# A change to a kernel

A Trainium2 kernel in raw Bass. Each change is traced through the code before it is run; then its result is given, and at the end why.

## The inputs

The reference program's inputs, by name, type and shape:

~~~text
L0_attn_x: float32 [8, 1024, 128]
L0_attn_ln_gamma: float32 [128]
L0_attn_ln_beta: float32 [128]
L0_attn_phazor_re: float32 [128]
L0_attn_phazor_im: float32 [128]
L0_attn_phazor_init_re: float32 [128]
L0_attn_phazor_init_im: float32 [128]
L0_attn_last_conv_re: float32 [128]
L0_attn_last_conv_im: float32 [128]
L0_attn_w1: float32 [128, 512]
L0_attn_b1: float32 [512]
L0_attn_w2: float32 [512, 128]
L0_attn_b2: float32 [128]
L0_ffn_router_w: float32 [8, 128]
L0_ffn_w1: float32 [8, 256, 128]
L0_ffn_b1: float32 [8, 256]
L0_ffn_w2: float32 [8, 128, 256]
L0_ffn_b2: float32 [8, 128]
~~~

## The kernel

This version passes the check below. Parts that the changes do not touch are left out, as marked.

~~~python
import concourse.bass as bass
from concourse import mybir
from contextlib import ExitStack
BATCHES, LENGTH, D = 8, 1024, 128
FF = 512
EXPERTS, EF = 8, 256
TILE = 128
TPB = LENGTH // TILE
TOKENS = BATCHES * LENGTH
HALF = 512
FC = FF // 128
EC = EF // 128
EPS = 1e-5
(GAMMA, BETA, P_RE, P_IM, INIT_RE, INIT_IM, LAST_RE, LAST_IM) = range(8)
B1 = 8
MB1 = B1 + FC
MB2 = MB1 + EXPERTS * EC
COLS = MB2 + EXPERTS
EXP_HALVINGS = 7
EXP_DEGREE = 10
EXP_LARGEST = 104.0
LARGE = 3.0e38
STEP = 32
POWERS = 10
SPARE = 8
PAIRS = [(a, b) for a in range(EXPERTS) for b in range(a + 1, EXPERTS)]
NP = len(PAIRS)
ROW = 272
REGION = TOKENS + TILE
ZERO_ROW = NP * REGION
PACK = 11
GROUP = 4
NOWHERE = 2 * ZERO_ROW
R_RES, R_PA, R_PB, R_ID = D, 2 * D, 2 * D + 1, 2 * D + 2
EARLY_BATCHES = 6
EARLY = (EARLY_BATCHES * LENGTH - NP * (TILE - 1)) // TILE
TILES = (TOKENS + NP * (TILE - 1)) // TILE
SKIPPED = 1 << 16
ROWBUFS = 3
INS = 8
OUTS = 4
RING = 4
def block_moe_kernel(nc, x, cols, w1, w2, b2, router, mw1, mw2, out):
# ... lines 44 to 48 left out
    ALU = mybir.AluOpType
    ACT = mybir.ActivationFunctionType
    AX = mybir.AxisListType.X
# ... lines 52 to 54 left out
    with ctx, nc.allow_low_precision(reason="counts of at most 64 are whole in bf16"):
        def sb(name, shape, dt=f32):
            return ctx.enter_context(nc.sbuf_tensor(name, shape, dt))
        def sem(name):
            return ctx.enter_context(nc.semaphore(name))
# ... lines 60 to 68 left out
        ident = sb("ident", [128, 128])
        h_hi = sb("h_hi", [128, LENGTH], f32r)
        h_lo = sb("h_lo", [128, LENGTH], f32r)
        mw1_c = sb("mw1_c", [128, EXPERTS * EF])
        mw2_sb = sb("mw2_sb", [128, EXPERTS * EC * D])
        b2_all = sb("b2_all", [128, EXPERTS * EF])
        work = sb("work", [128, 18, LENGTH])
        def slot(k):
            return work[:, k, :]
        def tiled(ap):
            return ap.rearrange("p (j d) -> p j d", d=D)
        in_re, in_im, out_re, out_im = slot(0), slot(1), slot(2), slot(3)
        hn, xn = tiled(slot(4)), tiled(slot(5))
        u, vr, vi = slot(6), slot(7), slot(8)
        x1, h2 = [tiled(slot(9)), tiled(slot(13))], tiled(slot(10))
        silu = [slot(11), slot(12)]
        xm_t = slot(14)
        w1_sb, w1_g = work[:, 15, 0:FF], work[:, 15, FF:2 * FF]
        mw1_sb = work[:, 16:18, :].rearrange("p a b -> p (a b)")
        diag = work[:, 9:11, :].rearrange("p a b -> p (a b)")
        diag2 = slot(11)
        ring = [mw1_sb[:, k * 2 * EF:(k + 1) * 2 * EF] for k in range(RING)]
        b2_rows, b2_lo = work[0:2, 12, 0:HALF], work[0:2, 12, HALF:LENGTH]
        b2_hi = h_hi[0:2, 0:HALF]
        b2_first = work[0:2, 13, 0:HALF]
        rows = [sb(f"rows{q}", [128, TPB, ROW]) for q in range(ROWBUFS)]
        mag = sb("mag", [128, 7])
        abs_p, decay_factor = mag[:, 3:4], mag[:, 6:7]
        inv_abs = sb("inv_abs", [128, 1])
        start_v = sb("start_v", [128, 4])
        neg_init_re = sb("neg_init_re", [128, 1])
        yk = sb("yk", [128, EXP_DEGREE])
        zz = sb("zz", [128, POWERS, 2])
        sq = sb("sq", [128, 4])
        low_high = sb("low_high", [128, 2, 2, STEP])
        prod = sb("prod", [128, 4, 2, STEP])
        stats0 = sb("stats0", [128, TPB, 6])
        stats1 = sb("stats1", [128, TPB, 6])
        stats2 = sb("stats2", [128, TPB, 6])
        mom0 = [sb(f"mom0{q}", [128, TPB, 2]) for q in range(2)]
        mom1 = sb("mom1", [128, TPB, 2])
        mom2 = sb("mom2", [128, TPB, 2])
        half_pow = sb("half_pow", [128, TPB])
# ... lines 112 to 139 left out
        before = [sb(f"before{q}", [128, NP], bf16) for q in range(2)]
# ... lines 141 to 193 left out
        sorted_dram = nc.dram_tensor("sorted_rows", (NP * REGION + TILE, ROW), f32, kind="Internal").ap()
        def bank(name, k=1):
            return ctx.enter_context(nc.psum_tensor(name, [128, k * HALF], f32))
# ... lines 197 to 217 left out
        s_vc = sem("vector_const_order")
# ... lines 219 to 225 left out
        s_tab = sem("tables_ready")
        s_wsplit = sem("weights_split")
        s_aw = sem("scalar_weight_order")
        s_whi = sem("weights_high")
# ... lines 230 to 232 left out
        s_fold = sem("bias_folded")
        s_folded = sem("folded_weights_ready")
        s_po = sem("pool_order")
        s_vo = sem("vector_order")
# ... lines 237 to 241 left out
        s_u = sem("u_ready")
        s_ui = sem("u_im_ready")
        s_vi = sem("v_im_ready")
        s_ti = sem("out_im_ready")
        s_conv = sem("conv_ready")
        s_t2 = sem("conv_turned")
# ... lines 248 to 251 left out
        s_t3 = sem("h2_turned")
        s_hi = sem("h_hi_ready")
# ... lines 254 to 290 left out
        LAST = BATCHES - 1
        def after(eng, semaphore, count):
            if count > 0:
                eng.wait_ge(semaphore, count)
        def batch_of(t, b):
            return t[:, b * TPB:(b + 1) * TPB, :]
        def tile_of(t, b, j):
            return t[:, b * TPB + j, :]
        def half(ap, h):
            return ap[:, h * HALF:(h + 1) * HALF]
        fast = [low_high[:, m, 0:1, :].to_broadcast([128, STEP, STEP]) for m in range(2)]
        slow = [low_high[:, m, 1, :].unsqueeze(2).to_broadcast([128, STEP, STEP]) for m in range(2)]
        def grid(ap):
            return ap.rearrange("p (h l) -> p h l", l=STEP)
        def live(b):
            return 0 <= b <= LAST
        def live_tile(s):
            return 0 <= s < TILES
        def xm_of(b):
            return rows[b % ROWBUFS][:, :, 0:D]
        def x2_of(b):
            return rows[b % ROWBUFS][:, :, R_RES:R_RES + D]
# ... lines 313 to 328 left out
        def both_experts(packed):
            at = (EXPERTS - 1) * EF
            return packed & at, (packed >> PACK) & at
        def tile_range(stage):
            return (0, EARLY) if stage == 0 else (EARLY, TILES)
# ... lines 334 to 373 left out
        def _(pool):
            g = nc.gpsimd
            made, ordered = [0], [0]
            def link(ins):
                made[0] += 1
                ins.then_inc(s_pc, 1)
                pool.wait_ge(s_pc, made[0])
            def then(ins):
                ins.then_inc(s_po, 1)
                ordered[0] += 1
                pool.wait_ge(s_po, ordered[0])
            g.memset(half_pow[:, :], 0.5)
            g.memset(neg_half[:, :], -0.5)
# ... lines 387 to 390 left out
            g.affine_select(out=ident[:, :], in_=ident[:, :], compare_op=ALU.not_equal, fill=1.0, base=0,
                            pattern=[[-1, 128]], channel_multiplier=1).then_inc(s_ident, 1)
            pool.wait_ge(s_par, 16)
            link(g.tensor_tensor(mag[:, 0:2], par[:, P_RE:P_RE + 2], par[:, P_RE:P_RE + 2], ALU.mult))
            link(g.tensor_tensor(mag[:, 2:3], mag[:, 0:1], mag[:, 1:2], ALU.add))
# ... lines 396 to 399 left out
            g.memset(ones_f[:, :], 1.0).then_inc(s_flat, 1)
            def decay():
                pool.wait_ge(s_mag, 1)
                y, q = mag[:, 4:5], mag[:, 5:6]
                link(g.tensor_scalar(y, abs_p, EXP_LARGEST, None, ALU.min))
# ... lines 405 to 412 left out
                for _ in range(EXP_HALVINGS):
                    link(g.tensor_scalar(q, q, 2.0, q, ALU.add, ALU.mult))
                g.tensor_scalar(decay_factor, q, 1.0, None, ALU.add).then_inc(s_decay, 1)
            def sort_constants():
                g.memset(strict[:, :], 1.0)
                g.memset(ones_b[:, :], 1.0)
                g.memset(first_n[:, :], 0.0)
                for q in range(ROWBUFS):
                    g.memset(rows[q][:, :, R_ID + 1:], 0.0)
                g.iota(token[:, :], [[TILE, BATCHES * TPB]], base=0, channel_multiplier=1)
                g.iota(spill_i[:, :], [[TILE, NP]], base=TILE, channel_multiplier=0)
                g.iota(all_i[:, :], [[TOKENS, NP]], base=0, channel_multiplier=0)
                g.memset(zeros[:, :], 0.0).then_inc(s_zeros, 1)
                g.iota(thr_i[:, :], [[TILE, BATCHES * TPB]], base=TILE, channel_multiplier=0)
                g.iota(slot_i[:, :], [[1, TILES]], base=0, channel_multiplier=0)
                g.iota(row_i[:, :], [[TILE, TILES]], base=TILE, channel_multiplier=-1)
                g.iota(base_i[:, :], [[0, 1]], base=TILE - NOWHERE, channel_multiplier=REGION)
                link(g.iota(pair_i[:, :], [[0, 1]], base=0, channel_multiplier=1))
                link(g.affine_select(out=strict[:, :], in_=strict[:, :], compare_op=ALU.is_gt, fill=0.0, base=0,
                                     pattern=[[1, 128]], channel_multiplier=-1))
                g.tensor_copy(strict_b[:, :], strict[:, :])
                g.tensor_copy(region_b[:, 0, :], all_i[:, :])
                g.tensor_copy(region_b[:, 1, :], spill_i[:, :])
                g.tensor_copy(thr[:, :], thr_i[:, :])
                g.tensor_copy(slot_n[:, :], slot_i[:, :])
                g.tensor_scalar(first_n[0:1, :], slot_i[0:1, :], float(TILE), float(NOWHERE), ALU.mult, ALU.add)
                g.tensor_copy(row_n[:, :], row_i[:, :])
                g.tensor_copy(base_t[:, :], base_i[:, :])
                g.tensor_copy(pair_t[:, :], pair_i[:, :]).then_inc(s_const, 1)
            def x0_scales(b):
                pool.wait_ge(s_x0m, b + 1)
                after(pool, s_sc0, b)
                after(pool, s_hn, b - 1)
                after(pool, s_xn, b - 1)
                var = mom0[b % 2][:, :, 1]
                g.tensor_tensor(var_eps[:, 0, :], var, eps[:, :], ALU.add)
                g.tensor_tensor(tmp[:, 2, :], mom0[b % 2][:, :, 0], neg_one[:, :], ALU.mult)
                then(g.tensor_scalar(var_eps[:, 1, :], var, 1.0 + EPS, EPS * EPS, ALU.mult, ALU.add))
                then(g.tensor_tensor(scale0[b % 2][:, :, :].rearrange("p a b -> p (a b)"),
                                     var_eps[:, :, :].rearrange("p a b -> p (a b)"), neg_half[:, :], ALU.pow))
                g.tensor_tensor(shift0[b % 2][:, :, :], tmp[:, 2:3, :].to_broadcast([128, 2, TPB]), scale0[b % 2][:, :, :],
                                ALU.mult).then_inc(s_sc0, 1)
            def x1_scales(b):
                pool.wait_ge(s_x1m, b + 1)
                after(pool, s_h2, b)
                g.tensor_tensor(tmp[:, 0, :], mom1[:, :, 0], neg_one[:, :], ALU.mult)
                then(g.tensor_tensor(tmp[:, 1, :], mom1[:, :, 1], eps[:, :], ALU.add))
                then(g.tensor_tensor(scale1[:, :], tmp[:, 1, :], neg_half[:, 0:TPB], ALU.pow))
                g.tensor_tensor(shift1[:, :], tmp[:, 0, :], scale1[:, :], ALU.mult).then_inc(s_sc1, 1)
            def x2_scales(b):
                pool.wait_ge(s_x2m, b + 1)
                after(pool, s_xm, b)
                g.tensor_tensor(tmp[:, 6, :], mom2[:, :, 0], neg_one[:, :], ALU.mult)
                then(g.tensor_tensor(tmp[:, 7, :], mom2[:, :, 1], eps[:, :], ALU.add))
                then(g.tensor_tensor(scale2[:, :], tmp[:, 7, :], neg_half[:, 0:TPB], ALU.pow))
                g.tensor_tensor(shift2[:, :], tmp[:, 6, :], scale2[:, :], ALU.mult).then_inc(s_sc2, 1)
            def sort_rows(b, tiles):
                if tiles[0] == 0:
                    pool.wait_ge(s_pos, b + 1)
                    pool.wait_ge(s_prob, b + 1)
                    pool.wait_ge(s_xm, b + 1)
                for j in tiles:
                    g.indirect_dma_start(sorted_dram, bass.IndirectOffsetOnAxis(pos[b % 2][:, j:j + 1], 0),
                                         rows[b % ROWBUFS][:, j, :], None).then_inc(s_sort[b], 16)
            def iteration(i):
                b0, b1, b2, b3, chosen_b = i - 1, i + 1, i + 2, i + 3, i - 2
                if live(b1):
                    x1_scales(b1)
                if live(b0):
                    x2_scales(b0)
                if live(b3):
                    x0_scales(b3)
                if live(chosen_b):
                    sort_rows(chosen_b, range(TPB))
            decay()
            x0_scales(0)
            x0_scales(1)
            sort_constants()
            x1_scales(0)
            x0_scales(2)
            for i in range(LAST + 1):
                iteration(i)
            def store(s):
                pool.wait_ge(s_o, s + 1)
                k = s % OUTS
                g.indirect_dma_start(out_rows, bass.IndirectOffsetOnAxis(out_id[k][:, :], 0), result[k][:, :], None,
                                     bounds_check=TOKENS - 1, oob_is_err=False).then_inc(s_put[k], 16)
            x2_scales(LAST)
            for s in range(TILES + 1):
                if live_tile(s - 1):
                    store(s - 1)
                if Tail.positions_sixth <= s < Tail.positions_sixth + 4:
                    k = 2 * (s - Tail.positions_sixth)
                    sort_rows(LAST - 1, range(k, k + 2))
                if Tail.positions < s <= Tail.positions + TPB:
                    k = s - Tail.positions - 1
                    sort_rows(LAST, range(k, k + 1))
        @block.scalar
        def _(a):
            s_ = nc.scalar
            a.wait_ge(s_par, 16)
            def load_table(function, k):
                s_.activation(spare_a[:, k:k + 1], par[:, BETA:BETA + 1], function)
            load_table(ACT.Silu, 0)
            def silu_act(b, c):
                for h in range(2):
                    k = b * 2 * FC + 2 * c + h
                    a.wait_ge(s_up, k + 1)
                    after(a, s_dn, b * FC + (c - 1))
                    s_.activation(half(silu[c % 2], h), up_p[k % 3][:, :], ACT.Silu, bias=b1_all[:, c:c + 1])\
                        .then_inc(s_silu, 1)
            def conv_input(b):
                a.wait_ge(s_t1, b + 1)
                after(a, s_ui, b)
                s_.activation(u, turn_p[:, :], ACT.Identity, bias=par[:, BETA:BETA + 1],
                              scale=par[:, GAMMA:GAMMA + 1]).then_inc(s_u, 1)
            def x1_norm(b):
                a.wait_ge(s_sc1, b + 1)
                after(a, s_t3, b)
                for j in range(TPB):
                    last = s_.activation(h2[:, j, :], x1[b % 2][:, j, :], ACT.Identity, bias=shift1[:, j:j + 1],
                                         scale=scale1[:, j:j + 1])
                last.then_inc(s_h2, 1)
            def high(b):
                a.wait_ge(s_t3, b + 1)
                after(a, s_up, b * 2 * FC)
                s_.activation(h_hi[:, :], turn_p[:, :], ACT.Copy).then_inc(s_hi, 1)
            def x0_norm(b):
                a.wait_ge(s_sc0, b + 1)
                after(a, s_t1, b)
                for j in range(TPB):
                    last = s_.activation(hn[:, j, :], tile_of(resid, b, j), ACT.Identity,
                                         bias=shift0[b % 2][:, 1, j:j + 1], scale=scale0[b % 2][:, 1, j:j + 1])
                last.then_inc(s_hn, 1)
            def x0_plain_norm(b):
                after(a, s_x1, b)
                for j in range(TPB):
                    last = s_.activation(xn[:, j, :], tile_of(resid, b, j), ACT.Identity,
                                         bias=shift0[b % 2][:, 0, j:j + 1], scale=scale0[b % 2][:, 0, j:j + 1])
                last.then_inc(s_xn, 1)
            def x2_norm(b):
                a.wait_ge(s_sc2, b + 1)
                for j in range(TPB):
                    last = s_.activation(xm_of(b)[:, j, :], x2_of(b)[:, j, :], ACT.Identity, bias=shift2[:, j:j + 1],
                                         scale=scale2[:, j:j + 1])
                last.then_inc(s_xm, 1)
            def xm_copy(b):
                a.wait_ge(s_t4, b + 1)
                after(a, s_rt, b)
                s_.activation(xm_t, turn_p[:, :], ACT.Copy).then_inc(s_xmt, 1)
            def probabilities(b):
                q = rows[b % ROWBUFS]
                a.wait_ge(s_gap, b + 1)
                s_.activation(th[:, :, :], gap[:, :, :], ACT.Tanh).then_inc(s_tanh, 1)
                a.wait_ge(s_tanh, b + 1)
                s_.activation(q[:, :, R_PA:R_PA + 1], th[:, :, :], ACT.Identity, bias=half_pow[:, 0:1], scale=0.5)
                s_.activation(q[:, :, R_PB:R_PB + 1], th[:, :, :], ACT.Identity, bias=half_pow[:, 0:1], scale=-0.5)\
                    .then_inc(s_prob, 1)
            def iteration(i):
                b0, b1, b2, b3, chosen_b = i - 1, i + 1, i + 2, i + 3, i - 2
                if live(i):
                    silu_act(i, 0)
                    silu_act(i, 1)
                if live(b2):
                    conv_input(b2)
                if live(b1):
                    x1_norm(b1)
                if live(i):
                    silu_act(i, 2)
                if live(chosen_b):
                    probabilities(chosen_b)
                if live(b0):
                    x2_norm(b0)
                    xm_copy(b0)
                if live(i):
                    silu_act(i, 3)
                if live(b1):
                    high(b1)
                if live(b2):
                    x0_plain_norm(b2)
                if live(b3):
                    x0_norm(b3)
            def bias_diagonals():
                a.wait_ge(s_flat, 1)
                s_.activation(centre_f[:, :], ident[:, :], ACT.Identity, bias=neg_mean[:, :])
                for k in range(EXPERTS * EC):
                    s_.activation(diag[:, k * 128:(k + 1) * 128], ident[:, :], ACT.Copy,
                                  scale=par[:, MB1 + k:MB1 + k + 1])
                for e in range(EXPERTS):
                    last = s_.activation(diag2[:, e * D:(e + 1) * D], ident[:, :], ACT.Copy,
                                         scale=par[:, MB2 + e:MB2 + e + 1])
                last.then_inc(s_diag, 1)
            def folded_copies():
                for k in range(4):
                    a.wait_ge(s_fold, k + 1)
                    s_.activation(half(mw1_c, k), (up_p + [route_p])[k][:, :], ACT.Copy).then_inc(s_folded, 1)
                for k in range(2):
                    a.wait_ge(s_fold, 4 + k + 1)
                    rows_of = b2_all[:, k * 4 * EF:(k + 1) * 4 * EF].rearrange("p (e f) -> p e f", f=EF)
                    s_.activation(rows_of[:, :, 0:D], up_p[k][:, :].rearrange("p (e d) -> p e d", d=D), ACT.Copy)\
                        .then_inc(s_folded, 1)
# ... lines 614 to 625 left out
            s_.activation(in_re, out_re, ACT.Copy, scale=par[:, INIT_RE:INIT_RE + 1])
            s_.activation(vi, out_re, ACT.Copy, scale=par[:, INIT_IM:INIT_IM + 1]).then_inc(s_ire, 1)
            x0_norm(1)
            x0_plain_norm(0)
# ... lines 630 to 639 left out
            def x_copy(s):
                a.wait_ge(s_xt, s + 1)
                after(a, s_mid, s - 1)
                s_.activation(xt[s % 2][:, :], xt_p, ACT.Identity, bias=one_col[:, :]).then_inc(s_xs, 1)
            def gelu(s):
                a.wait_ge(s_mid, s + 1)
                after(a, s_y, s - 1)
                s_.activation(hid_t[s % 2][:, :], mid_p[s % 2][:, :], ACT.Gelu).then_inc(s_gelu, 1)
            def weights(s):
                if s == 0:
                    a.wait_ge(s_table, 1)
                    a.wait_ge(s_folded, 4)
                if s == EARLY:
                    a.wait_ge(s_table, 2)
                if s % GROUP == 0:
                    n = min(GROUP, TILES - s)
                    a.load(packed_a[s // GROUP % 2][0:n], table[32:33, s:s + n])
                at = both_experts(a.snap(packed_a[s // GROUP % 2][s % GROUP]))
                after(a, s_mid, s - RING + 1)
                for k in range(2):
                    last = s_.activation(ring[s % RING][:, k * EF:(k + 1) * EF], mw1_c[:, bass.ds(at[k], EF)], ACT.Copy)
                last.then_inc(s_rw, 1)
# ... lines 662 to 677 left out
        def _(pe):
            t = nc.tensor
            def turned(src, done):
                for j in range(TPB):
                    last = t.transpose(turn_p[:, j * TILE:(j + 1) * TILE], src(j), ident[:, :])
                last.then_inc(done, 1)
            def mlp_up(b, c):
                if c == 0:
                    pe.wait_ge(s_lo, b + 1)
                k = slice(c * 128, (c + 1) * 128)
                for h in range(2):
                    n = b * 2 * FC + 2 * c + h
                    after(pe, s_silu, n - 2)
                    dst = up_p[n % 3][:, :]
                    t.matmul(dst, w1_hi[:, k], half(h_lo, h), start=True, stop=False)
                    t.matmul(dst, w1_hi[:, k], half(h_hi, h), start=False, stop=False)
                    t.matmul(dst, w1_lo[:, k], half(h_hi, h), start=False, stop=True).then_inc(s_up, 1)
# ... lines 695 to 708 left out
            def conv_turn(b):
                pe.wait_ge(s_conv, b + 1)
                if b == 0:
                    pe.wait_ge(s_u, 2)
                after(pe, s_lo, b)
                turned(lambda j: vi[:, j * TILE:(j + 1) * TILE], s_t2)
            def hn_turn(b):
                pe.wait_ge(s_hn, b + 1)
                if b == 1:
                    pe.wait_ge(s_u, 1)
                else:
                    after(pe, s_x1, b)
                turned(lambda j: hn[:, j, :], s_t1)
            def h2_turn(b):
                pe.wait_ge(s_h2, b + 1)
                if live(b + 1):
                    pe.wait_ge(s_u, b + 2)
                after(pe, s_xmt, b - 1)
                turned(lambda j: h2[:, j, :], s_t3)
            def xm_turn(b):
                pe.wait_ge(s_xm, b + 1)
                if live(b + 3):
                    pe.wait_ge(s_u, b + 4)
                if b == LAST:
                    pe.wait_ge(s_table, 1)
                turned(lambda j: xm_of(b)[:, j, :], s_t4)
            def route(b):
                pe.wait_ge(s_xmt, b + 1)
                after(pe, s_pos, b)
                for j in range(TPB):
                    last = t.matmul(logit_p[:, j, :], xm_t[:, j * TILE:(j + 1) * TILE], router_sb[:, :],
                                    start=True, stop=True)
                last.then_inc(s_rt, 1)
# ... lines 742 to 758 left out
            def tile_counts(stage):
                b = EARLY_BATCHES if stage == 0 else BATCHES
                pe.wait_ge(s_chosen, b)
                if stage == 0:
                    pe.wait_ge(s_xmt, b - 1)
                else:
                    pe.wait_ge(s_xmt, BATCHES)
                t.matmul(count_p, before[b % 2][:, :], ones_b[:, 0:1], start=True, stop=True)\
                    .then_inc(s_tc, 1)
            def tile_sums(stage):
                pe.wait_ge(s_tn, stage + 1)
                t.matmul(sum_p, strict[0:NP, 0:NP], n_tiles[:, :], start=True, stop=True).then_inc(s_ts, 1)
            def tile_facts(stage):
                pe.wait_ge(s_tf, stage + 1)
                n = tile_range(stage)[1] - tile_range(stage)[0]
                t.matmul(fact_p[:, 0:n], facts[:, :], inside[:, 0:n], start=True, stop=True)
                t.matmul(valid_p[:, 0:n], valid_b[:, :], inside[:, 0:n], start=True, stop=True).then_inc(s_tp, 1)
            def iteration(i):
                b0, b1, b2, chosen_b = i - 1, i + 1, i + 2, i - 2
                early = i == 0
                if early:
                    mlp_up(i, 0)
                if live(b1):
                    conv_turn(b1)
                if live(i):
                    if not early:
                        mlp_up(i, 0)
                    mlp_up(i, 1)
                if live(b2):
                    hn_turn(b2)
                if live(i):
                    mlp_down(i, 0)
                    mlp_up(i, 2)
                if live(chosen_b):
                    place(chosen_b)
                    if chosen_b == EARLY_BATCHES - 1:
                        tile_counts(0)
                if live(i):
                    mlp_down(i, 1)
                    if chosen_b == EARLY_BATCHES - 1:
                        tile_sums(0)
                if live(b0):
                    if chosen_b == EARLY_BATCHES - 1:
                        tile_facts(0)
                        pe.wait_ge(s_table, 1)
                    xm_turn(b0)
                if live(i):
                    mlp_up(i, 3)
                if live(b1):
                    h2_turn(b1)
                if live(i):
                    mlp_down(i, 2)
                if live(b0):
                    route(b0)
                if live(i):
                    mlp_down(i, 3)
# ... lines 815 to 824 left out
            for k in range(4):
                dst = (up_p + [route_p])[k][:, :]
                t.matmul(dst, centre_f[:, :], half(mw1_sb, k), start=True, stop=False)
                t.matmul(dst, mean_f[:, :], half(diag, k), start=False, stop=True).then_inc(s_fold, 1)
            hn_turn(1)
            for k in range(2):
                pe.wait_ge(s_folded, k + 1)
                t.matmul(up_p[k][:, :], ones_f[:, :], half(diag2, k), start=True, stop=True).then_inc(s_fold, 1)
            conv_turn(0)
            h2_turn(0)
            pe.wait_ge(s_wsplit, 1)
            pe.wait_ge(s_b1, 1)
            pe.wait_ge(s_folded, 6)
            for i in range(0, LAST + 1):
                iteration(i)
            def tile_up(s):
                pe.wait_ge(s_xs, s + 1)
                pe.wait_ge(s_rw, s + 1)
                if s < 2:
                    pe.wait_ge(s_silu, BATCHES * 2 * FC)
                after(pe, s_gelu, s - 1)
                for c in range(2 * EC):
                    last = t.matmul(mid_p[s % 2][:, c * TILE:(c + 1) * TILE], ring[s % RING][:, c * 128:(c + 1) * 128],
                                    xt[s % 2][:, :], start=True, stop=True)
                last.then_inc(s_mid, 1)
            def tile_turn(s):
                pe.wait_ge(s_in[s % INS], 16 * (s // INS + 1))
                if s == 0:
                    pe.wait_ge(s_x2, BATCHES)
                after(pe, s_xs, s)
                t.transpose(xt_p, tin[s % INS][:, 0:D], ident[:, :]).then_inc(s_xt, 1)
            def tile_down(s, a_at, b_at):
                pe.wait_ge(s_gelu, s + 1)
                after(pe, s_o, s - 1)
                for c in range(2 * EC):
                    e = c // EC
                    at = (a_at, b_at)[e] + (c % EC) * D
                    last = t.matmul(y_p[s % 2][:, e * D:(e + 1) * D], hid_t[s % 2][:, c * 128:(c + 1) * 128],
                                    mw2_sb[:, bass.ds(at, D)], start=c % EC == 0, stop=c % EC == EC - 1,
                                    skip_group_check=True)
                last.then_inc(s_y, 1)
            def experts_of(s):
                if s == 0:
                    pe.wait_ge(s_table, 1)
                if s == EARLY:
                    pe.wait_ge(s_table, 2)
                if s % GROUP == 0:
                    n = min(GROUP, TILES - s)
                    pe.load(packed_pe[s // GROUP % 2][0:n], table[32:33, s:s + n])
                return both_experts(pe.snap(packed_pe[s // GROUP % 2][s % GROUP]))
# ... lines 875 to 901 left out
        def _(v):
            d = nc.vector
            made, taken, ordered, chose, tabled = [0], [0], [0], [0], [0]
            def link(ins, meanwhile=None):
                made[0] += 1
                ins.then_inc(s_vc, 1)
                if meanwhile is not None:
                    meanwhile()
                v.wait_ge(s_vc, made[0])
            def mark(ins):
                ins.then_inc(s_vo, 1)
                ordered[0] += 1
                return ordered[0]
            def then(ins):
                v.wait_ge(s_vo, mark(ins))
            def chain(ins):
                ins.then_inc(s_tv, 1)
                chose[0] += 1
                v.wait_ge(s_tv, chose[0])
            def chain_t(ins):
                ins.then_inc(s_tv2, 1)
                tabled[0] += 1
                v.wait_ge(s_tv2, tabled[0])
            def take_wait():
                taken[0] += 1
                k = taken[0] % SPARE
                d.memset(spare_v[:, k:k + 1], 0.0)
            def statistics(src, stats, tiles=range(TPB)):
                take_wait()
                for j in tiles:
                    last = d.bn_stats(stats[:, j, :], src(j))
                return last
            def aggregates(stats, mom, done):
                take_wait()
                for j in range(TPB):
                    last = d.bn_aggr(mom[:, j, :], stats[:, j, :])
                last.then_inc(done, 1)
            def moments(src, stats, mom, done):
                then(statistics(src, stats))
                aggregates(stats, mom, done)
            def x2_sum(b):
                v.wait_ge(s_dn, (b + 1) * FC)
                if live(b - ROWBUFS):
                    v.wait_ge(s_sort[b - ROWBUFS], 16 * TPB)
                d.tensor_tensor(x2_of(b), tiled(down_p[:, :]), batch_of(resid, b), ALU.add).then_inc(s_x2, 1)
            def x2_stats(b):
                v.wait_ge(s_x2, b + 1)
                after(v, s_sc2, b)
                moments(lambda j: x2_of(b)[:, j, :], stats2, mom2, s_x2m)
            def x1_sum(b):
                v.wait_ge(s_t2, b + 1)
                v.wait_ge(s_xn, b + 1)
                after(v, s_h2, b - 1)
                if b == 0:
                    v.wait_ge(s_fold, 4)
                d.tensor_tensor(x1[b % 2], xn, tiled(turn_p[:, :]), ALU.add).then_inc(s_x1, 1)
                v.wait_ge(s_x1, b + 1)
                after(v, s_sc1, b)
                moments(lambda j: x1[b % 2][:, j, :], stats1, mom1, s_x1m)
            def x_statistics(b):
                v.wait_ge(s_x, b * 16 + 16)
                after(v, s_x0m, b)
                return mark(statistics(lambda j: tile_of(resid, b, j), stats0))
            def x_moments(b, counted):
                v.wait_ge(s_vo, counted)
                after(v, s_sc0, b - 1)
                aggregates(stats0, mom0[b % 2], s_x0m)
            def rotate_re(b):
                v.wait_ge(s_u, b + 1)
                after(v, s_conv, b)
                return mark(d.tensor_tensor(vr, u, in_re, ALU.mult))
            def rotate_im(b):
                after(v, s_t2, b)
                d.tensor_tensor(vi, u, in_im, ALU.mult).then_inc(s_ui, 1)
            def scans(b, rotated):
                decay = decay_factor.to_broadcast([128, LENGTH])
                v.wait_ge(s_vo, rotated)
                then(d.tensor_tensor_scan(vr, decay, vr, start_v[:, 0:1], ALU.mult, ALU.add))
                v.wait_ge(s_ui, b + 1)
                d.tensor_tensor_scan(vi, decay, vi, start_v[:, 1:2], ALU.mult, ALU.add).then_inc(s_vi, 1)
                then(d.tensor_tensor(vr, vr, out_re, ALU.mult))
                v.wait_ge(s_vi, b + 1)
                d.tensor_tensor(vi, vi, out_im, ALU.mult).then_inc(s_ti, 1)
            def convolution(b):
                v.wait_ge(s_ti, b + 1)
                d.tensor_tensor(vi, vr, vi, ALU.subtract).then_inc(s_conv, 1)
            def low(b):
                v.wait_ge(s_hi, b + 1)
                d.tensor_tensor(h_lo[:, :], turn_p[:, :], h_hi[:, :].bitcast(f32), ALU.subtract).then_inc(s_lo, 1)
            def wide(ap, n=EXPERTS):
                return ap.to_broadcast([128, TPB, n])
            def choose(b):
                v.wait_ge(s_rt, b + 1)
                chain(d.tensor_reduce(best[:, :, :], logit_p, AX, ALU.max))
                chain(d.tensor_tensor(scored[:, :, :], logit_p, wide(best[:, :, :]), ALU.is_equal))
                chain(d.tensor_tensor(scored[:, :, :], scored[:, :, :], wide(order[:, :, :]), ALU.mult))
                chain(d.tensor_reduce(pick1[:, :, :], scored[:, :, :], AX, ALU.max))
                chain(d.tensor_tensor(first[:, :, :], scored[:, :, :], wide(pick1[:, :, :]), ALU.is_equal))
                chain(d.scalar_tensor_tensor(out=masked[:, :, :], in0=first[:, :, :], scalar=-LARGE, in1=logit_p,
                                             op0=ALU.mult, op1=ALU.add))
                chain(d.tensor_reduce(runner[:, :, :], masked[:, :, :], AX, ALU.max))
# ... lines 1003 to 1014 left out
                if b == 0:
                    d.tensor_copy(before[1][:, :], in_batch[:, :]).then_inc(s_chosen, 1)
                else:
                    if b == LAST:
                        v.wait_ge(s_tc, 1)
                    d.tensor_tensor(before[(b + 1) % 2][:, :], before[b % 2][:, :], in_batch[:, :], ALU.add)\
                        .then_inc(s_chosen, 1)
            def positions(b):
                v.wait_ge(s_place, b + 1)
                chain(d.tensor_tensor(placed[:, :, :], place_p, chosen[:, :, :], ALU.mult))
                d.tensor_copy(rows[b % ROWBUFS][:, :, R_ID:R_ID + 1].bitcast(u32), batch_of2(token, b))
                if live(b - 2):
                    v.wait_ge(s_sort[b - 2], 16 * TPB)
                d.tensor_reduce(pos[b % 2][:, :].unsqueeze(2), placed[:, :, :], AX, ALU.add).then_inc(s_pos, 1)
            def batch_of2(ap, b):
                return ap[:, b * TPB:(b + 1) * TPB].unsqueeze(2)
            def pair_facts():
                v.wait_ge(s_const, 1)
                chain_t(d.tensor_scalar(run_cmp[:, :], run_start[:, :], pair_t[:, :], None, ALU.is_le))
                d.tensor_reduce(ab_sum[:, 0:1], run_cmp[:, :], AX, ALU.add)
                chain_t(d.tensor_tensor(run_cmp[:, :], run_cmp[:, :], run_weight[:, :], ALU.mult))
                chain_t(d.tensor_reduce(ab_sum[:, 1:2], run_cmp[:, :], AX, ALU.add))
                chain_t(d.tensor_tensor(ab_sum[:, 1:2], ab_sum[:, 1:2], pair_t[:, :], ALU.add))
                chain_t(d.tensor_scalar(ab_sum[:, 1:2], ab_sum[:, 1:2], float(EF << PACK), float(EF << PACK),
                                        ALU.mult, ALU.add))
                d.scalar_tensor_tensor(out=facts[:, 32:33], in0=ab_sum[:, 0:1], scalar=float(EF), in1=ab_sum[:, 1:2],
                                       op0=ALU.mult, op1=ALU.add)
            def tile_numbers(stage):
                v.wait_ge(s_tc, stage + 1)
                chain_t(d.tensor_copy(cnt[:, :], count_p))
                chain_t(d.tensor_scalar(reached[:, :], thr[:, :], 0.0 if stage == 0 else 1.0 - TILE, cnt[:, :],
                                        ALU.add, ALU.is_le))
                if stage == 0:
                    d.tensor_reduce(n_tiles[:, :], reached[:, :], AX, ALU.add).then_inc(s_tn, 1)
                else:
                    chain_t(d.tensor_reduce(n_tiles[:, :], reached[:, :], AX, ALU.add))
                    d.tensor_tensor(n_tiles[:, :], n_tiles[:, :], used[:, :], ALU.subtract).then_inc(s_tn, 1)
                v.wait_ge(s_tn, stage + 1)
            def tile_windows(stage):
                n = tile_range(stage)[1] - tile_range(stage)[0]
                v.wait_ge(s_ts, stage + 1)
                chain_t(d.tensor_copy(low_n[:, :], sum_p))
                if stage == 0:
                    chain_t(d.tensor_scalar(used[:, :], low_n[:, :], -1.0, float(EARLY), ALU.mult, ALU.add))
                    chain_t(d.tensor_scalar(used[:, :], used[:, :], 0.0, n_tiles[:, :], ALU.max, ALU.min))
                    chain_t(d.tensor_scalar(shift_n[:, :], low_n[:, :], -1.0, None, ALU.mult))
                else:
                    chain_t(d.tensor_tensor(shift_n[:, :], used[:, :], low_n[:, :], ALU.subtract))
                chain_t(d.tensor_tensor(high_n[:, :], low_n[:, :], n_tiles[:, :], ALU.add))
                d.tensor_scalar(facts[:, 0:1], shift_n[:, :], float(TILE), base_t[:, :], ALU.mult, ALU.add)
                chain_t(d.scalar_tensor_tensor(out=valid[:, :], in0=shift_n[:, :], scalar=-float(TILE), in1=cnt[:, :],
                                               op0=ALU.mult, op1=ALU.add))
                d.tensor_copy(valid_b[:, :], valid[:, :].to_broadcast([NP, 128]))
                chain_t(d.tensor_scalar(above[:, 0:n], slot_n[:, 0:n], low_n[:, :], None, ALU.is_ge))
                d.scalar_tensor_tensor(out=inside[:, 0:n], in0=slot_n[:, 0:n], scalar=high_n[:, :], in1=above[:, 0:n],
                                       op0=ALU.is_lt, op1=ALU.mult).then_inc(s_tf, 1)
            def tile_table(stage):
                low_s, high_s = tile_range(stage)
                n = high_s - low_s
                v.wait_ge(s_tp, stage + 1)
                d.tensor_tensor(fact_n[:, 0:n], fact_p[:, 0:n], first_n[:, 0:n], ALU.add)
                d.tensor_tensor(back_n[:, 0:n], valid_p[0:1, 0:n], row_n[0:1, 0:n], ALU.subtract)
                chain_t(d.tensor_tensor(beyond[:, 0:n], valid_p[:, 0:n], row_n[:, 0:n], ALU.is_lt))
                chain_t(d.scalar_tensor_tensor(out=fact_n[0:1, 0:n], in0=back_n[:, 0:n], scalar=0.0, in1=fact_n[0:1, 0:n],
                                               op0=ALU.min, op1=ALU.add))
                d.tensor_scalar(table[0:1, low_s:high_s], fact_n[0:1, 0:n], float(ZERO_ROW), None, ALU.min)
                d.tensor_copy(table[32:33, low_s:high_s], fact_n[32:33, 0:n])
                d.tensor_scalar(mask[:, low_s:high_s], beyond[:, 0:n], float(SKIPPED), None, ALU.mult)\
                    .then_inc(s_table, 1)
                v.wait_ge(s_table, stage + 1)
            def iteration(i):
                b0, b1, b2, b4, chosen_b = i - 1, i + 1, i + 2, i + 4, i - 2
                if live(b0):
                    x2_sum(b0)
                if live(b1):
                    x1_sum(b1)
                if live(b0):
                    x2_stats(b0)
                if live(chosen_b):
                    choose(chosen_b)
                if live(b4):
                    counted = x_statistics(b4)
                if live(b2):
                    rotated = rotate_re(b2)
                    rotate_im(b2)
                if live(b4):
                    x_moments(b4, counted)
                if live(chosen_b):
                    positions(chosen_b)
                if live(b2):
                    scans(b2, rotated)
                if chosen_b == EARLY_BATCHES - 1:
                    tile_numbers(0)
                    tile_windows(0)
                    tile_table(0)
                if live(b1):
                    low(b1)
                if live(b2):
                    convolution(b2)
            def weights():
                v.wait_ge(s_whi, 1)
                link(d.tensor_tensor(b2_lo, b2_rows, b2_hi.bitcast(f32), ALU.subtract))
                d.scalar_tensor_tensor(out=b2_hi_lo[:, :], in0=b2_lo, scalar=ident[0:2, 1:2], in1=b2_first,
                                       op0=ALU.mult, op1=ALU.add)
                d.tensor_tensor(w1_lo[:, :], w1_g, w1_hi[:, :].bitcast(f32), ALU.subtract).then_inc(s_wsplit, 1)
                v.wait_ge(s_b1raw, 1)
                d.tensor_tensor(b1_all[:, :], down_p[:, 0:FC], par[:, B1:B1 + FC], ALU.add).then_inc(s_b1, 1)
            def tables(early):
                v.wait_ge(s_mag, 1)
                link(d.reciprocal(inv_abs[:, :], abs_p))
                link(d.tensor_scalar(zz[:, 0, :], par[:, P_RE:P_RE + 2], inv_abs[:, :], None, ALU.mult))
                for k in range(1, POWERS):
                    d.tensor_tensor(sq[:, 0:2], zz[:, k - 1, :], zz[:, k - 1, :], ALU.mult)
                    last = d.tensor_tensor(sq[:, 2:3], zz[:, k - 1, 0:1], zz[:, k - 1, 1:2], ALU.mult)
                    link(last, lambda: early(k))
                    d.tensor_tensor(zz[:, k, 0:1], sq[:, 0:1], sq[:, 1:2], ALU.subtract)
                    link(d.tensor_scalar(zz[:, k, 1:2], sq[:, 2:3], 2.0, None, ALU.mult))
                    if k % 2 == 0 or k == POWERS - 1:
                        link(d.tensor_tensor(sq[:, 0:2], zz[:, k, :], zz[:, k, :], ALU.mult))
                        link(d.tensor_tensor(sq[:, 3:4], sq[:, 0:1], sq[:, 1:2], ALU.add))
                        link(d.tensor_scalar(sq[:, 3:4], sq[:, 3:4], -0.5, 1.5, ALU.mult, ALU.add))
                        link(d.tensor_scalar(zz[:, k, :], zz[:, k, :], sq[:, 3:4], None, ALU.mult))
                link(d.tensor_scalar(start_v[:, 0:2], par[:, LAST_RE:LAST_RE + 2], zz[:, 0, 0:1], None, ALU.mult))
                link(d.tensor_scalar(start_v[:, 2:4], par[:, LAST_RE:LAST_RE + 2], zz[:, 0, 1:2], None, ALU.mult))
                d.tensor_tensor(start_v[:, 0:1], start_v[:, 0:1], start_v[:, 3:4], ALU.subtract)
                d.tensor_tensor(start_v[:, 1:2], start_v[:, 1:2], start_v[:, 2:3], ALU.add)
                re, im = low_high[:, 0, :, :], low_high[:, 1, :, :]
                d.memset(re[:, :, 0:1], 1.0)
                link(d.memset(im[:, :, 0:1], 0.0))
                d.tensor_scalar(neg_init_re[:, :], par[:, INIT_RE:INIT_RE + 1], -1.0, None, ALU.mult)
                n, k = 1, 0
                while n < STEP:
                    z_re = zz[:, k::POWERS // 2, 0:1].to_broadcast([128, 2, n])
                    z_im = zz[:, k::POWERS // 2, 1:2].to_broadcast([128, 2, n])
                    p = [prod[:, m, :, 0:n] for m in range(4)]
                    d.tensor_tensor(p[0], re[:, :, 0:n], z_re, ALU.mult)
                    d.tensor_tensor(p[1], im[:, :, 0:n], z_im, ALU.mult)
                    d.tensor_tensor(p[2], re[:, :, 0:n], z_im, ALU.mult)
                    link(d.tensor_tensor(p[3], im[:, :, 0:n], z_re, ALU.mult))
                    d.tensor_tensor(re[:, :, n:2 * n], p[0], p[1], ALU.subtract)
                    last = d.tensor_tensor(im[:, :, n:2 * n], p[2], p[3], ALU.add)
                    n, k = 2 * n, k + 1
                    if n < STEP:
                        link(last)
                link(last)
                d.tensor_tensor(grid(out_re), slow[0], fast[0], ALU.mult)
                link(d.tensor_tensor(grid(vr), slow[1], fast[1], ALU.mult))
                d.tensor_tensor(out_re, out_re, vr, ALU.subtract).then_inc(s_ore, 1)
                d.tensor_tensor(grid(out_im), slow[0], fast[1], ALU.mult)
                link(d.tensor_tensor(grid(in_im), slow[1], fast[0], ALU.mult))
                link(d.tensor_tensor(out_im, out_im, in_im, ALU.add))
                v.wait_ge(s_ire, 1)
                d.scalar_tensor_tensor(out=in_im, in0=out_im, scalar=neg_init_re[:, :], in1=vi,
                                       op0=ALU.mult, op1=ALU.add)
                d.scalar_tensor_tensor(out=in_re, in0=out_im, scalar=par[:, INIT_IM:INIT_IM + 1], in1=in_re,
                                       op0=ALU.mult, op1=ALU.add).then_inc(s_tab, 1)
            def first_moments(k):
                if k == 2:
# ... lines 1173 to 1179 left out
                if k == 2 + TPB // 2:
                    v.wait_ge(s_vo, 1)
                    aggregates(stats0, mom0[0], s_x0m)
                if k == POWERS - 1:
                    x_moments(1, x_statistics(1))
            def flat_constants():
                for e in range(EXPERTS):
                    d.memset(order[:, :, e:e + 1], float(2 ** (EXPERTS - 1 - e)))
                for k, (p, q) in enumerate(PAIRS):
                    d.memset(pair_code[:, :, k:k + 1], float(2 ** (EXPERTS - 1 - p) + 2 ** (EXPERTS - 1 - q)))
                for k in range(1, EXPERTS - 1):
                    d.memset(run_start[:, k - 1:k], float(PAIRS.index((k, k + 1))))
                    d.memset(run_weight[:, k - 1:k], float(k + 1 - EXPERTS))
                link(d.memset(facts[:, :], 0.0))
            flat_constants()
            v.wait_ge(s_par, 16)
            tables(first_moments)
            v.wait_ge(s_decay, 1)
            v.wait_ge(s_tab, 1)
            rotated = rotate_re(0)
            rotate_im(0)
            scans(0, rotated)
            weights()
            convolution(0)
            rotated = rotate_re(1)
            x1_sum(0)
            rotate_im(1)
            x_moments(2, x_statistics(2))
            scans(1, rotated)
            low(0)
            convolution(1)
            x_moments(3, x_statistics(3))
            iteration(0)
            pair_facts()
            for i in range(1, LAST + 1):
                iteration(i)
            def experts_of(s):
                if s == EARLY:
                    v.wait_ge(s_table, 2)
                if s % GROUP == 0:
                    n = min(GROUP, TILES - s)
                    v.load(packed_v[s // GROUP % 2][0:n], table[32:33, s:s + n])
                return both_experts(v.snap(packed_v[s // GROUP % 2][s % GROUP]))
            def part(s, e):
                return tin[s % INS][:, (R_PA, R_PB)[e]:(R_PA, R_PB)[e] + 1]
            def first_bias(s):
                at[s] = experts_of(s)
                v.wait_ge(s_in[s % INS], 16 * (s // INS + 1))
                after(v, s_o, s - 1)
                d.scalar_tensor_tensor(out=biased[s % 2][:, :], in0=b2_all[:, bass.ds(at[s][0], D)], scalar=part(s, 0),
                                       in1=tin[s % INS][:, R_RES:R_RES + D], op0=ALU.mult, op1=ALU.add)\
                    .then_inc(s_b0, 1)
            def second_bias(s):
                v.wait_ge(s_b0, s + 1)
                d.scalar_tensor_tensor(out=biased[s % 2][:, :], in0=b2_all[:, bass.ds(at.pop(s)[1], D)],
                                       scalar=part(s, 1), in1=biased[s % 2][:, :], op0=ALU.mult, op1=ALU.add)\
                    .then_inc(s_b9, 1)
                after(v, s_put[s % OUTS], 16 * (s // OUTS))
                d.tensor_tensor(out_id[s % OUTS][:, :], tin[s % INS][:, R_ID:R_ID + 1].bitcast(u32), mask[:, s:s + 1],
                                ALU.bitwise_or)
            def first_expert(s):
                v.wait_ge(s_y, s + 1)
                v.wait_ge(s_b9, s + 1)
                d.scalar_tensor_tensor(out=biased[s % 2][:, :], in0=y_p[s % 2][:, 0:D], scalar=part(s, 0),
                                       in1=biased[s % 2][:, :], op0=ALU.mult, op1=ALU.add).then_inc(s_o1, 1)
            def second_expert(s):
                v.wait_ge(s_o1, s + 1)
                d.scalar_tensor_tensor(out=result[s % OUTS][:, :], in0=y_p[s % 2][:, D:2 * D], scalar=part(s, 1),
                                       in1=biased[s % 2][:, :], op0=ALU.mult, op1=ALU.add).then_inc(s_o, 1)
# ... lines 1249 to 1276 left out
def kernel(**inputs):
# ... lines 1278 to 1287 left out
    arrays = {
# ... lines 1289 to 1292 left out
        "b2": np.tile(p[a + "b2"], (2, HALF // D)),
# ... lines 1294 to 1299 left out
    args = [nc.dram_tensor(k, v.shape, mybir.dt.from_np(v.dtype), kind="ExternalInput").ap()
            for k, v in arrays.items()]
    args.append(nc.dram_tensor("out", (BATCHES, LENGTH, D), mybir.dt.float32, kind="ExternalOutput").ap())
# ... lines 1303 to 1305 left out
~~~

## The check

Each version is built for the chip and then run in the instruction-level simulator with its race detector on. The run must end, and the outputs must be finite and agree with the reference within bounds. A version can fail by a data race, a semaphore race, a deadlock, NaN or inf, wrong values, a read of memory that it has not written, or a refusal by the build. The simulator fills memory that was never written with NaN and refuses most reads of bytes that still belong to an earlier tile.

## Change 1, to the kernel above

~~~diff
--- before.py
+++ after.py
@@ -87,6 +87,7 @@
         mw1_sb = work[:, 16:18, :].rearrange("p a b -> p (a b)")
         diag = work[:, 9:11, :].rearrange("p a b -> p (a b)")
         diag2 = slot(11)
+        spare_rotated = slot(11), slot(14)
         ring = [mw1_sb[:, k * 2 * EF:(k + 1) * 2 * EF] for k in range(RING)]
         b2_rows, b2_lo = work[0:2, 12, 0:HALF], work[0:2, 12, HALF:LENGTH]
         b2_hi = h_hi[0:2, 0:HALF]
@@ -488,6 +489,11 @@
             x0_scales(0)
             x0_scales(1)
             sort_constants()
+            pool.wait_ge(s_u, 2)
+            pool.wait_ge(s_tab, 1)
+            g.tensor_tensor(spare_rotated[1], u, in_im, ALU.mult)
+            pool.wait_ge(s_fold, 6)
+            g.tensor_tensor(spare_rotated[0], u, in_re, ALU.mult).then_inc(s_ui, 1)
             x1_scales(0)
             x0_scales(2)
             for i in range(LAST + 1):
@@ -535,6 +541,8 @@
                 last.then_inc(s_h2, 1)
             def high(b):
                 a.wait_ge(s_t3, b + 1)
+                if b == 0:
+                    a.wait_ge(s_wsplit, 1)
                 after(a, s_up, b * 2 * FC)
                 s_.activation(h_hi[:, :], turn_p[:, :], ACT.Copy).then_inc(s_hi, 1)
             def x0_norm(b):
@@ -975,10 +983,16 @@
                 d.tensor_tensor(vi, u, in_im, ALU.mult).then_inc(s_ui, 1)
             def scans(b, rotated):
                 decay = decay_factor.to_broadcast([128, LENGTH])
-                v.wait_ge(s_vo, rotated)
-                then(d.tensor_tensor_scan(vr, decay, vr, start_v[:, 0:1], ALU.mult, ALU.add))
+                if rotated:
+                    v.wait_ge(s_vo, rotated)
+                else:
+                    after(v, s_conv, b)
+                    after(v, s_t2, b)
+                    v.wait_ge(s_ui, b + 1)
+                re, im = (vr, vi) if rotated else spare_rotated
+                then(d.tensor_tensor_scan(vr, decay, re, start_v[:, 0:1], ALU.mult, ALU.add))
                 v.wait_ge(s_ui, b + 1)
-                d.tensor_tensor_scan(vi, decay, vi, start_v[:, 1:2], ALU.mult, ALU.add).then_inc(s_vi, 1)
+                d.tensor_tensor_scan(vi, decay, im, start_v[:, 1:2], ALU.mult, ALU.add).then_inc(s_vi, 1)
                 then(d.tensor_tensor(vr, vr, out_re, ALU.mult))
                 v.wait_ge(s_vi, b + 1)
                 d.tensor_tensor(vi, vi, out_im, ALU.mult).then_inc(s_ti, 1)
@@ -1104,6 +1118,7 @@
                 if live(b2):
                     scans(b2, rotated)
                 if chosen_b == EARLY_BATCHES - 1:
+                    pair_facts()
                     tile_numbers(0)
                     tile_windows(0)
                     tile_table(0)
@@ -1199,18 +1214,15 @@
             rotated = rotate_re(0)
             rotate_im(0)
             scans(0, rotated)
+            convolution(0)
+            x_moments(2, x_statistics(2))
+            x1_sum(0)
             weights()
-            convolution(0)
-            rotated = rotate_re(1)
-            x1_sum(0)
-            rotate_im(1)
-            x_moments(2, x_statistics(2))
-            scans(1, rotated)
+            scans(1, None)
             low(0)
             convolution(1)
             x_moments(3, x_statistics(3))
             iteration(0)
-            pair_facts()
             for i in range(1, LAST + 1):
                 iteration(i)
             def experts_of(s):
~~~

### Trace

1. The hunks in order.
 - `spare_rotated` names slots 11 and 14 of `work`. Slot 11 also serves as `diag2` and `silu[0]`, slot 14 as `xm_t`.
 - Pool: two new multiplies read `u`, `in_im` and `in_re`, write slots 14 and 11, wait on `s_u`, `s_tab`, `s_fold`, and increment `s_ui`.
 - Scalar: `high(0)` gains a wait on `s_wsplit`.
 - `scans`: with `rotated` None, it waits on `s_conv`, `s_t2`, `s_ui` and scans from the spare slots into `vr`, `vi`.
 - `pair_facts` moves from after `iteration(0)` to just before `tile_numbers(0)`.
 - Vector set-up: `convolution(0)`, the batch 2 statistics and `x1_sum(0)` now precede `weights()`. `rotate_re(1)` and `rotate_im(1)` are gone.

2. Operands of the Pool multiplies. All are [128, 1024] float32 in SBUF, dim 0 is the partition, and no PSUM is named. The Trainium skill's GPSIMD reference forbids PSUM and lists `tensor_tensor` as ordinary work on each core's own partitions. Legal. The second multiply does not read what the first wrote, so the stale-read warning between Q7 cores does not apply here.

3. Are the sources ready? `in_re` carries `.then_inc(s_tab, 1)` as the last vector table instruction, with `in_im` written just before it on the same queue. Pool waits for `s_tab` 1. `u` for batch 1 is complete at `s_u` 2, from `conv_input(1)`. Both are waited for before the first multiply.

4. Could `s_ui` be met by the wrong increment? Vector's `rotate_im(0)` makes it 1. The second Pool multiply makes it 2. The Pool one needs `s_u` 2, and `conv_input(1)` has `after(a, s_ui, b)` with b=1, so the value 2 always follows the value 1. `scans(0)` waits for 1, which only `rotate_im(0)` can supply. Next, `rotate_im(2)` makes 3, issued on vector after `scans(1, None)` has waited for 2. The increments form one chain.

5. Is `u` overwritten under Pool? `conv_input(2)` waits `s_ui` ≥ 2. Only the second Pool multiply increments, so the first needs covering too. Every Q7 core handles its instructions in FIFO order and the completion is for all eight cores, so the second's completion covers each core's share of the first. The same fact covers slot 14 for the vector scan.

6. Slot 11. `diag2` is read by the fold matmuls that make `s_fold` 5 and 6, since the first four are made by the `diag` loop. Pool waits `s_fold` 6 before writing slot 11, after those reads and after the scalar writes that fed them. The next writer is `silu_act(0, 0)`, waiting `s_up` 1. That comes from `mlp_up(0, 0)`, which waits `s_lo` 1, and `low(0)` follows `scans(1, None)` on vector, whose first scan is awaited by `then`. Closed.

7. Slot 14. The first multiply writes it without `s_fold`, and `diag2` is only slot 11. The printed names put only `xm_t` there, first written by `xm_copy(0)` in scalar iteration 1, after `s_t4` 1. That chain passes `x2_sum(0)` on vector, which comes after `scans(1)` waited `s_vi` 2. The read is finished by then.

8. `scans(1, None)`. Writing `vr` requires that `convolution(0)` has read it: `after(v, s_conv, 1)`. Writing `vi` requires the PE transposes of batch 0 to be done: `after(v, s_t2, 1)`. `s_ui` ≥ 2 comes before the first scan. Then `s_vi` 2 and `s_ti` 2 are incremented and awaited as before. In other calls, does `if rotated` ever see zero? `mark` increments before returning, so its value is at least 1. The unused mark for batch 1 drops out of both `ordered` and `s_vo` together, so the counts still agree.

9. Can Pool's early block deadlock? `x1_scales(0)` now sits behind `s_u` 2 and `s_fold` 6. `s_u` 2 needs `hn_turn(1)`, whose `s_hn` 2 needs `s_sc0` 2, already produced. `s_fold` 6 needs `s_folded` 2 from scalar. The scalar order in lines 630 to 639 is left out. PE, however, has fold 5 and 6, then `conv_turn(0)` waiting `s_u` 2, then `h2_turn(0)`. `x1_norm(0)` needs `x1_sum(0)`, hence `s_t2` 1, so in a program that already runs, `conv_input(1)` and the first two folded copies must precede it on scalar. Neither Pool wait depends on `x1_scales(0)`. No cycle there.

10. The vector reorder. `x1_sum(0)` before `weights()`: it waits `s_t2`, `s_xn` and `s_fold` 4. `x1[0]` is slot 9, half of `diag`, freed at `s_fold` 4. Does `conv_turn(0)` need `weights()`? PE waits `s_wsplit` and `s_b1` only after `h2_turn(0)`. `weights()` itself waits `s_whi` and `s_b1raw`. Formerly it preceded `convolution(0)`, so their producers cannot lie behind `conv_turn(0)` on PE or behind work that depends on it on scalar.

11. What `weights()` reads late: `b2_hi` is `h_hi[0:2, 0:HALF]`, and `high(0)` overwrites `h_hi`. Formerly the chain through `convolution(0)` protected it. Now `x1_sum(0)` can release `x1_norm(0)`, `h2_turn(0)` and `high(0)` while `weights()` is pending. The added `a.wait_ge(s_wsplit, 1)` closes this, since `s_wsplit` is on a vector instruction after the linked `b2_lo` subtraction. Slots 12 and 13 hold `b2_lo` and `b2_first`. Slot 13 is next written by `x1_sum(1)` on vector in `iteration(0)`, and slot 12 by `silu_act(0, 1)`, behind PE's wait for `s_wsplit`. Does `high(0)` cycle with vector? `weights()` precedes `low(0)`, which is what waits for `s_hi`. No.

12. Statistics. `x_moments(2)` writes `mom0[0]` and waits `s_sc0` 1, so the Pool read of batch 0 is done. `x_moments(3)` waits `s_sc0` 2. In `iteration(0)`, `x_moments(4)` needs `s_sc0` 3, from `x0_scales(2)`, which Pool reaches once `s_x1m` is 1, and vector issued that before. `stats0` reuse keeps its `s_x0m` waits.

13. PSUM. `x1_sum(0)` reads `turn_p` after `s_t2` 1. The following writer, `h2_turn(0)`, waits `s_h2` 1, which depends on that sum. `b1_all` reads `down_p` after `s_b1raw`, and PE waits `s_b1` before the batches.

14. `pair_facts()` at i=7 (chosen_b=5) runs once, before `tile_windows(0)`. It writes `facts[:, 32:33]`, while `facts` was zeroed at the start. PE reads `facts` only after `s_tf` 1, incremented later on vector with several awaited `chain_t` instructions between. The `s_tv2` counting follows execution order through `tabled`. Values are unchanged.

15. Values of batch 1: the products are the same float32 products of `u` with `in_re` and `in_im`, index 0 feeding `vr` and index 1 feeding `vi`. They are not swapped.

16. Weighing. No fault stands. The riskiest access is the late read of `b2_hi` against `high(0)`, closed by `a.wait_ge(s_wsplit, 1)`; next is Pool's write of slot 11, closed by `pool.wait_ge(s_fold, 6)`. The remaining risk is in the scalar and PE set-up lines that are left out. The forecast is that the version passes.

Verdict before the run: it passes the check (chance of passing: 87 in 100).

### Result

The version passed the check. It also gave the right result on a Trainium2 chip.

## Why change 1 passed

A near version failed with a data race:

~~~text
RaceCondition: Single-core race (core 0)
WRITE(h_hi) without proper synchronization with prior op READ(h_hi) which is DVE instruction #233, but this WRITE is only synchronized with DVE instructions through #232.
Prior Instruction I-10174 : DVE TensorTensor wait:S[weights_high]>=1 out=[dt.float32@work_set+12800:[[18432, 2], [1, 512]]] in=[dt.float32@work_set+12288:[[18432, 2], [1, 512]], dt.float32@h_hi_set:[[1024, 2], [1, 512]]] op=AluOpType.subtract  update:S[vector_const_order]++1
[cut]
~~~

From that version to this one:

~~~diff
--- before.py
+++ after.py
@@ -542,4 +542,6 @@
             def high(b):
                 a.wait_ge(s_t3, b + 1)
+                if b == 0:
+                    a.wait_ge(s_wsplit, 1)
                 after(a, s_up, b * 2 * FC)
                 s_.activation(h_hi[:, :], turn_p[:, :], ACT.Copy).then_inc(s_hi, 1)
~~~

The easiest place to break was the move of `x1_sum(0)` ahead of `weights()`. The first instruction of `weights()` reads `b2_hi`, which is `h_hi[0:2, 0:HALF]`. In the old order that read was complete before `convolution(0)`, and so before `conv_turn(0)`, `x1_sum(0)`, `x1_norm(0)`, `h2_turn(0)` and `high(0)`. In the new order `x1_sum(0)` can start that chain while the read is pending.

The near version differs only by the missing `a.wait_ge(s_wsplit, 1)` in `high(0)`. Its message names DVE instruction #233: a subtract waiting for `weights_high`, writing at element 12800 (slot 12 plus 512), reading 2 partitions of 512 from `h_hi`, updating `vector_const_order`. That is the linked `b2_lo` subtraction. The write of `h_hi`, evidently `high(0)`'s activation, was ordered only through #232. This is likely the last aggregate of `x1_sum(0)`, directly before `weights()`.

With the added wait, `s_wsplit` is incremented by the later `w1_lo` subtraction, after `link` has awaited the `b2_lo` one, so the overwrite follows the read. The deciding rule, that a write must be ordered after earlier reads on another engine, comes from the message. The buffer alias comes from the code.

The trace in hindsight. The forecast was right. Step 11 decided it: it found `b2_hi` inside `h_hi`, the lost protection through `convolution(0)`, and the wait on `s_wsplit` that closes it, and the near version's message confirms that pair. Steps 9 and 10 argue partly from scalar and PE set-up lines that are left out; the pass settles their deadlock doubts for the simulated run, and the reported right result on a chip agrees. Recounted: `s_ui` goes 1, 2, 3 in steps 4 and 5, and `chosen_b` is 5 at i=7 in step 14.

To carry over. When set-up work that reads an alias of a buffer is moved after the instruction that starts the chain towards that buffer's next writer on another engine, check that the writer now waits for the read itself.
